# Moving the pad-row stores into the expert phase and reassigning the first landing credit

A Trainium2 kernel in raw Bass, reviewed for correctness before it was run.

## The reference

~~~python
import numpy as np
import jax
import jax.numpy as jnp
def _softmax(x, axis=-1):
    return jax.nn.softmax(x, axis=axis)
def _gelu(x):
    return jax.nn.gelu(x, approximate=True)
def _silu(x):
    return jax.nn.silu(x)
def _sigmoid(x):
    return jax.nn.sigmoid(x)
def _layernorm(x, axis=-1, eps=1e-05):
    m = jnp.mean(x, axis=axis, keepdims=True)
    v = jnp.var(x, axis=axis, keepdims=True)
    return (x - m) / jnp.sqrt(v + eps)
def _scatter_add(tgt, idx, src, axis=0):
    return tgt.at[idx].add(src)
def _segment_sum(src, seg, n):
    return jax.ops.segment_sum(src, seg, n)
kernel_name = 'mk_seq_preln_d1_jaxref_r4_292138'
def setup_inputs(seed: int=0):
    np.random.seed(seed)
    _w = jnp.asarray
    def _L0_attn_setup():
        import jax, jax.numpy as jnp
        import numpy as np
        DIM = 256
        N_HEADS = 16
        HEAD_DIM = DIM // N_HEADS
        D_LATENT = 64
        B, T = (1, 1024)
        key = jax.random.key(seed)
        ks = jax.random.split(key, 6)
        s = 0.02
        return {'x': jax.random.normal(ks[0], (B, T, DIM), dtype=jnp.float32), 'W_DKV': jax.random.normal(ks[1], (DIM, D_LATENT), dtype=jnp.float32) * s, 'W_UK': jax.random.normal(ks[2], (D_LATENT, DIM), dtype=jnp.float32) * s, 'W_UV': jax.random.normal(ks[3], (D_LATENT, DIM), dtype=jnp.float32) * s, 'W_UQ': jax.random.normal(ks[4], (DIM, DIM), dtype=jnp.float32) * s, 'W_O': jax.random.normal(ks[5], (DIM, DIM), dtype=jnp.float32) * s}
    _L0_attn_in = _L0_attn_setup()
    def _L0_ffn_setup():
        import jax, jax.numpy as jnp
        import numpy as np
        D_MODEL = 256
        D_FF = 512
        NUM_EXPERTS = 8
        TOP_K = 2
        BATCH, SEQ = (2, 512)
        key = jax.random.key(seed)
        ks = jax.random.split(key, 5)
        s = 0.02
        x = jax.random.normal(ks[0], (BATCH, SEQ, D_MODEL), jnp.float32)
        Wr = jax.random.normal(ks[1], (D_MODEL, NUM_EXPERTS), jnp.float32) * s
        temp = jnp.ones((1,), jnp.float32)
        W1 = jax.random.normal(ks[2], (NUM_EXPERTS, D_MODEL, 2 * D_FF), jnp.float32) * s
        b1 = jnp.zeros((NUM_EXPERTS, 2 * D_FF), jnp.float32)
        W2 = jax.random.normal(ks[3], (NUM_EXPERTS, D_FF, D_MODEL), jnp.float32) * s
        b2 = jnp.zeros((NUM_EXPERTS, D_MODEL), jnp.float32)
        return {'x': x, 'Wr': Wr, 'temp': temp, 'W1': W1, 'b1': b1, 'W2': W2, 'b2': b2}
    _L0_ffn_in = _L0_ffn_setup()
    _d = {'L0_attn_x': _L0_attn_in['x'], 'L0_attn_W_DKV': _L0_attn_in['W_DKV'], 'L0_attn_W_UK': _L0_attn_in['W_UK'], 'L0_attn_W_UV': _L0_attn_in['W_UV'], 'L0_attn_W_UQ': _L0_attn_in['W_UQ'], 'L0_attn_W_O': _L0_attn_in['W_O'], 'L0_ffn_Wr': _L0_ffn_in['Wr'], 'L0_ffn_temp': _L0_ffn_in['temp'], 'L0_ffn_W1': _L0_ffn_in['W1'], 'L0_ffn_b1': _L0_ffn_in['b1'], 'L0_ffn_W2': _L0_ffn_in['W2'], 'L0_ffn_b2': _L0_ffn_in['b2']}
    _x0 = _d['L0_attn_x']
    _d['L0_attn_x'] = jax.random.normal(jax.random.fold_in(jax.random.key(seed), 1), (4, 1024, 256), dtype=_x0.dtype)
    del _x0
    return _d
def reference(L0_attn_x, L0_attn_W_DKV, L0_attn_W_UK, L0_attn_W_UV, L0_attn_W_UQ, L0_attn_W_O, L0_ffn_Wr, L0_ffn_temp, L0_ffn_W1, L0_ffn_b1, L0_ffn_W2, L0_ffn_b2):
    def _L0_attn_ref(x, W_DKV, W_UK, W_UV, W_UQ, W_O):
        import jax, jax.numpy as jnp
        import numpy as np
        DIM = 256
        N_HEADS = 16
        HEAD_DIM = DIM // N_HEADS
        D_LATENT = 64
        B, T = (1, 1024)
        b, t, d = x.shape
        h, hd = (N_HEADS, HEAD_DIM)
        c_kv = x @ W_DKV
        k = (c_kv @ W_UK).reshape(b, t, h, hd)
        v = (c_kv @ W_UV).reshape(b, t, h, hd)
        q = (x @ W_UQ).reshape(b, t, h, hd)
        scale = 1.0 / jnp.sqrt(jnp.asarray(hd, x.dtype))
        scores = jnp.einsum('bqhd,bkhd->bhqk', q, k) * scale
        causal = jnp.tril(jnp.ones((t, t), dtype=bool))
        scores = jnp.where(causal, scores, jnp.asarray(-jnp.inf, scores.dtype))
        probs = jax.nn.softmax(scores, axis=-1)
        ctx = jnp.einsum('bhqk,bkhd->bqhd', probs, v).reshape(b, t, d)
        return ctx @ W_O
    def _L0_ffn_ref(x, Wr, temp, W1, b1, W2, b2):
        import jax, jax.numpy as jnp
        import numpy as np
        D_MODEL = 256
        D_FF = 512
        NUM_EXPERTS = 8
        TOP_K = 2
        BATCH, SEQ = (2, 512)
        B, S, D = x.shape
        xf = x.reshape(-1, D)
        logits = xf @ Wr / temp
        topw, topi = jax.lax.top_k(logits, TOP_K)
        topw = jax.nn.softmax(topw, axis=-1)
        out = jnp.zeros_like(xf)
        for e in range(NUM_EXPERTS):
            h = xf @ W1[e] + b1[e]
            a, g = jnp.split(h, 2, axis=-1)
            y = a * jax.nn.silu(g) @ W2[e] + b2[e]
            we = jnp.sum(jnp.where(topi == e, topw, 0.0), axis=-1, keepdims=True)
            out = out + y * we
        return out.reshape(B, S, D)
    x = L0_attn_x
    x = x + _L0_attn_ref(_layernorm(x, axis=-1), L0_attn_W_DKV, L0_attn_W_UK, L0_attn_W_UV, L0_attn_W_UQ, L0_attn_W_O)
    x = x + _L0_ffn_ref(_layernorm(x, axis=-1), L0_ffn_Wr, L0_ffn_temp, L0_ffn_W1, L0_ffn_b1, L0_ffn_W2, L0_ffn_b2)
    return x
_drawn_inputs = setup_inputs
def setup_inputs(seed=0):
    import zlib
    import numpy as np
    out = dict(_drawn_inputs(seed))
    spreads = {'L0_ffn_b1': (0.0, 0.8), 'L0_ffn_b2': (0.0, 0.8)}
    factors = {'L0_attn_W_DKV': 8.0,
     'L0_attn_W_UK': 8.0,
     'L0_attn_W_UV': 8.0,
     'L0_attn_W_UQ': 8.0,
     'L0_attn_W_O': 8.0,
     'L0_ffn_W1': 3.029,
     'L0_ffn_W2': 3.007}
    for name, (base, spread) in spreads.items():
        noise = np.random.default_rng([zlib.crc32(name.encode()), seed]).standard_normal(out[name].shape)
        drawn = base * np.exp(spread * noise) if base else spread * noise
        out[name] = jnp.asarray(drawn.astype(out[name].dtype))
    for name, factor in factors.items():
        out[name] = (out[name] * factor).astype(out[name].dtype)
    return out
~~~

## The kernel before

This version passed the check below.

Parts that the change does not touch are left out, as marked.

~~~python
import math
from contextlib import ExitStack
import concourse.bass as bass
from concourse import mybir
F32 = mybir.dt.float32
F32R = mybir.dt.float32r
BF16 = mybir.dt.bfloat16
I32 = mybir.dt.int32
ALU = mybir.AluOpType
ACT = mybir.ActivationFunctionType
AX = mybir.AxisListType
P = 128
BATCH, SEQ, D = 4, 1024, 256
NTOK = BATCH * SEQ
DC = D // P
LAT = 64
HEADS, HD = 16, 16
QUAD = 4
NQUAD = BATCH * HEADS // QUAD
CHUNK = 512
NCHUNK = NTOK // CHUNK
TPC = CHUNK // P
QT = SEQ // P
EPS = 1e-5
SCALE = HD ** -0.5
EXPERTS, TOP, FF = 8, 2, 512
FC = FF // P
PARTS = 3
RUNS = [(0, 0, 3), (3 * HD, 0, 2), (5 * HD, 0, 1)]
STACK = 6 * HD
MAXROWS = STACK + PARTS
MASKED = -3.0e38
LOW, HIGH = 16512, 229344
BYTES = {F32: 4, F32R: 4, I32: 4, BF16: 2}
# ... lines 35 to 50 left out
def project_phase(nc, block, life, dram, stacks, room, x, w_dkv, w_uk, w_uv, w_uq):
    with ExitStack() as ctx:
        def sb(name, shape, dt=F32):
            return room(name, shape, dt)
        def ps(name, shape, dt=F32):
            return ctx.enter_context(nc.psum_tensor(name, shape, dt))
        def sem(name):
            return life.enter_context(nc.semaphore(name))
# ... lines 59 to 226 left out
        def _(dve):
            def statistics(n, c):
                dve.wait_ge(x_ok[c], (rounds(n, c) + 1) * 16)
                dve.sem_inc(stats_turn, 1)
                for t in range(TPC):
                    last = nc.vector.bn_stats(stats[:, t, :], x_in[c][:, t, :])
                last.then_inc(stats_chain, 1)
                if not isinstance(n, int) or n >= 1:
                    dve.wait_ge(xn_ok, n)
                    dve.sem_inc(stats_turn, 1)
                dve.wait_ge(stats_chain, n + 1)
                dve.sem_inc(stats_turn, 1)
                for t in range(TPC):
                    last = nc.vector.bn_aggr(mean_var[:, t, :], stats[:, t, :])
# ... lines 241 to 260 left out
            for p in range(2):
                for s in range(2):
                    dve.sem_inc(part_out[s][p], 16)
                dve.sem_inc(v_st[p], 16)
            for s in range(2):
                dve.sem_inc(rest_ok[s], 1)
            dve.sem_inc(v_ok, 1)
            statistics(0, 0)
            normalise(0, 0)
# ... lines 270 to 316 left out
RING = 4
EARLY_STACKS = 2
STACKS_AT = 5
LOADS = 2 * len(RUNS)
HALF = 512
PER_HALF = HALF // P
UNITS = QT + PER_HALF
TOTAL = NQUAD * UNITS
PER_QUAD = UNITS * QUAD
PROB_BLOCKS = [(0, 0), (3, 0), (1, 0), (2, 0), (0, 1), (7, 1), (1, 1), (6, 1), (2, 1), (5, 1), (3, 1), (4, 1)]
MAX_BLOCKS = [(4, 0), (2, 0), (5, 0), (6, 1), (3, 0), (0, 0), (7, 1), (4, 1), (6, 0), (1, 0), (7, 0), (5, 1)]
HALF_DONE = [max(u for u, (_, half) in enumerate(PROB_BLOCKS) if half == h) + 1 for h in range(2)]
STACKS_BYTES = 2048 + 2 * 2048 + 2 * 4096 + 2 * RING * 8192 + 256
ATTENTION_BYTES = 42304
class Stacks:
    def __init__(self, nc, life, sb, dram):
# ... lines 333 to 342 left out
        self.const0 = life.enter_context(nc.semaphore("b_const0"))
        self.const_ok = life.enter_context(nc.semaphore("b_const_ok"))
        self.ones_ok = life.enter_context(nc.semaphore("b_ones_ok"))
        self.ok = [life.enter_context(nc.semaphore(f"b_stack_ok{w}")) for w in range(RING)]
        self.v_ok = [life.enter_context(nc.semaphore(f"b_v_in_ok{w}")) for w in range(2)]
# ... lines 348 to 360 left out
    EARLY_ONES, ONES = 2, 2 + RING
# ... lines 362 to 373 left out
W_RING = 4
W1_COLS = DC * 2 * FF
W_COLS = W1_COLS + FC * D
PIECE = 256
PIECES = W_COLS // PIECE
W_ORDER = (3, 4, 5, 6, 7, 2, 0, 1)
W_STAGES = 3
W_KEPT = EXPERTS - W_STAGES
W_LOAD_AT = (1, 2, 4, 6, 7, 9, 10, 12)
W_STORE_AT = (4, 6, 8, 9, 11)
SPLIT_FIRST, SPLIT_UNITS = UNITS, 20
class Weights:
    def __init__(self, nc, life, room, dram, w1, w2):
# ... lines 387 to 389 left out
        self.raw_ok = [life.enter_context(nc.semaphore(f"w_raw_ok{n}")) for n in range(W_STAGES)]
        self.stored = [life.enter_context(nc.semaphore(f"w_stored{n}")) for n in range(W_STAGES)]
        self.high_ok = life.enter_context(nc.semaphore("w_high_ok"))
        self.split_ok = life.enter_context(nc.semaphore("w_split_ok"))
        self.parts_in = [life.enter_context(nc.semaphore(f"w_parts_in{n}")) for n in range(2)]
# ... lines 395 to 439 left out
def attention_phase(nc, block, life, dram, stacks, projected, room, banks, route, weights):
    NM, NS = 4, 3
    NP = 16
    LEAD = UNITS + 4
    COMBINE_STEPS = 5
    TURN = 2
    LAG = 2
    HT = QUAD * QT
    DIAGONALS = QUAD * QT
# ... lines 449 to 460 left out
    def sem(name):
        return life.enter_context(nc.semaphore(name))
# ... lines 463 to 716 left out
BT = SEQ // P
REGION = NTOK + P
ROW_W, ROW_ID, ROW = D, D + 1, D + 2
SLOT_TILES = (TOP * NTOK + EXPERTS * (P - 1)) // P
ROW_BUFS = 6
SLOT_UNROLL = 2 * ROW_BUFS
SLOT_LEAD = 2 + (SLOT_TILES - 2) % SLOT_UNROLL
AHEAD = 3
TABLE = SLOT_TILES + AHEAD
SPARE = TABLE - TOP * NTOK // P
AHEAD_OF = 1
SEGMENTS = EXPERTS + 1
MOST = NTOK // P
OUT_ROWS = NTOK + P
PAIRS = BT // 2
SCALES = DC * SEQ // CHUNK
BIG = 3.0e38
# ... lines 734 to 738 left out
NARROW = [(kind, b, t) for kind, b in (("project", 0), ("turn", 0), ("project", 1)) for t in range(PAIRS)]
INVERT_AT = (9 * UNITS + PER_HALF, 13 * UNITS + PER_HALF)
ROOT_AT = TOTAL - 12
POWER_AT = TOTAL - 6
SCATTER_AT = range(TOTAL - 6, TOTAL - 2)
class Route:
    def __init__(self, nc, life, early, freed, low, bias, banks, dram, x, w_o, w_r, temp, b_dram, weights, loaded,
                 second_row, out):
        def sem(name):
            return life.enter_context(nc.semaphore(name))
# ... lines 749 to 764 left out
        self.second_row = [low("c_second_row0", [P, BT, ROW]), second_row]
        self.pad_row = low("r_pad_row", [P, ROW])
        self.ident = early("m_ident", [P, P])
        self.tile_expert = early("m_tile_expert", [1, TABLE], I32)
# ... lines 769 to 853 left out
        self.slot_ok = sem("r_slot_ok")
        self.first_in_slot = two(sem, "r_first_in_slot")
        self.second_in_slot = sem("r_second_in_slot")
        self.second_ok = sem("r_second_ok")
        self.pad_row_ok = sem("r_pad_row_ok")
        self.pad_slot_ok = sem("r_pad_slot_ok")
        self.spare_st = sem("r_spare_st")
        self.tables_ok = sem("r_tables_ok")
    def follow(self, turn_bank, prob_sc_ok, prob_ok, pv_ok, max_done, rows_ok, v_aug_ok, acc_out, ctx_st):
        self.prob_sc_ok, self.prob_ok, self.pv_ok, self.max_done = prob_sc_ok, prob_ok, pv_ok, max_done
        self.rows_ok, self.v_aug_ok, self.acc_out, self.ctx_st = rows_ok, v_aug_ok, acc_out, ctx_st
        self.ring = [self.banks[n] for n in range(4) if n != turn_bank]
        self.router_ps = [self.banks[n][:, 0:3 * EXPERTS * BT].rearrange("p (k n) -> p k n", k=3)
                          for n in (turn_bank, 6)]
        self.wide = self.ring + [self.banks[4]]
        self.turn_ps = [self.banks[5], self.banks[7]]
    def load_den(self, sp, b):
        if b >= 2:
            sp.wait_ge(self.inv_den_ok, b - 1)
        sp.dma_start(self.den_in[b % 2][:], self.dram["den"][b * HEADS:(b + 1) * HEADS, :].rearrange(
            "h (t n) -> (h t) n", n=P)).then_inc(self.den_in_ok[b % 2], 16)
    def store_inverse(self, sp, b):
        sp.wait_ge(self.inv_den_ok, b + 1)
        sp.dma_start(self.dram["inv"][b * HEADS:(b + 1) * HEADS, :].rearrange("h (t n) -> (h t) n", n=P),
                     self.inv_den[:]).then_inc(self.inv_den_st, 16)
    def load_scale(self, sp, b):
        sp.wait_ge(self.inv_den_st, 16 * (b + 1))
        if b:
            sp.wait_ge(self.heads_ok, b * SCALES)
        for c in range(DC):
            of = self.dram["inv"][b * HEADS + c * P // HD:b * HEADS + (c + 1) * P // HD, :]
            sp.dma_start(self.scale[:, c, :], of.unsqueeze(1).to_broadcast([P // HD, HD, SEQ])).then_inc(
                self.scale_in_ok, 16)
    def load_heads(self, sp, b):
        if b:
            sp.wait_ge(self.proj_ok, b * PAIRS)
        context = self.dram["ctx"].rearrange("g (q s) n -> s (g q) n", s=2)[0]
        sp.dma_start(self.heads[:], context[b * D:(b + 1) * D, :].rearrange("(c p) n -> p c n", p=P)).then_inc(
            self.heads_in_ok, 16)
    def load_x(self, sp, b):
        x = self.sources[0]
        if b >= 2:
            sp.wait_ge(self.x2_st[b % 2], 16 * (b // 2))
            sp.wait_ge(self.xn_ok, (b - 1) * PAIRS)
        sp.dma_start(self.x2[b % 2][:], x[b * SEQ:(b + 1) * SEQ, :].rearrange("(t p) d -> p t d", p=P)).then_inc(
            self.x_in_ok[b % 2], 16)
    def store_x2(self, sp, b):
        sp.wait_ge(self.x2_ok, (b + 1) * PAIRS)
        sp.dma_start(self.out[b * SEQ:(b + 1) * SEQ, :].rearrange("(t p) d -> p t d", p=P),
                     self.x2[b % 2][:]).then_inc(self.x2_st[b % 2], 16)
    def denominators(self, sp, b):
        for p in range(2):
            sp.wait_ge(self.ctx_st[p], 32 * 2 * (b + 1))
        self.load_den(sp, b)
    def sync_first(self, sp):
        _, w_o, w_r, temp, _ = self.sources
        sp.wait_ge(self.prob_sc_ok, PER_QUAD * (NQUAD - 3))
        self.load_heads(sp, 0)
        sp.wait_ge(self.prob_sc_ok, PER_QUAD * (NQUAD - 2))
        self.load_scale(sp, 0)
        self.load_x(sp, 0)
        sp.dma_start(self.wr[:], w_r.rearrange("(c p) n -> p c n", p=P)).then_inc(self.small_in, 16)
        sp.dma_start(self.temp_in[:], temp.rearrange("(o n) -> o n", o=1).to_broadcast([P, 1])).then_inc(
            self.small_in, 16)
        sp.wait_ge(self.v_aug_ok, NQUAD)
        sp.dma_start(self.wo[:], w_o.rearrange("(c p) n -> p c n", p=P)).then_inc(self.small_in, 16)
        self.load_x(sp, 1)
    def sync_second(self, sp):
        self.load_scale(sp, 1)
        self.load_heads(sp, 1)
        self.store_inverse(sp, 2)
        self.store_x2(sp, 0)
        self.load_x(sp, 2)
    def sync_third(self, sp):
        self.load_scale(sp, 2)
        self.load_heads(sp, 2)
        self.store_x2(sp, 1)
    def sync(self, sp):
        b_dram = self.sources[4]
        nc, dram, pad_row = self.nc, self.dram, self.pad_row
        self.load_den(sp, 3)
        self.store_inverse(sp, 3)
        self.load_scale(sp, 3)
        self.load_heads(sp, 3)
        self.load_x(sp, 3)
        self.store_x2(sp, 2)
        for layer in range(2):
            self.weights.load_parts(sp, W_STAGES, layer)
        sp.wait_ge(self.pad_row_ok, 1)
        sp.dma_start(self.out[NTOK:OUT_ROWS, :], pad_row[:, 0:D]).then_inc(self.spare_st, 16)
        for n in range(SPARE):
            first = EXPERTS * REGION + n * P
            sp.dma_start(dram["rows"][first:first + P, :], pad_row[:]).then_inc(self.spare_st, 16)
        self.store_x2(sp, 3)
        sp.wait_ge(self.second_in_slot, 16 * BT * 2)
        for e in range(EXPERTS):
            for n in range(2):
                sp.dma_start(self.bias[n][:, e, :], b_dram[n][e:e + 1, :].to_broadcast(
                    [P, b_dram[n].shape[1]])).then_inc(self.loaded, 16)
        sp.wait_ge(self.pad_slot_ok, 1)
        for e in range(EXPERTS):
            first = sp.value_load(self.pad_slot[0:1, e:e + 1], min_val=0, max_val=EXPERTS * REGION - P)
            sp.dma_start(dram["rows"][bass.ds(first, P), :], pad_row[:]).then_inc(self.spare_st, 16)
    def rows_written(self, eng, batches):
        for p in range(2):
            eng.wait_ge(self.first_in_slot[p], 16 * BT * ((batches + 1 - p) // 2))
        eng.wait_ge(self.second_in_slot, 16 * BT * batches)
    def pads_written(self, eng):
        eng.wait_ge(self.spare_st, 16 * (1 + SPARE + EXPERTS))
    def tokens_written(self, eng):
        for p in range(2):
            eng.wait_ge(self.x2_st[p], 16 * BATCH // 2)
    def constants(self, pool):
        nc = self.nc
        for tile, value in ((self.ident, 0.0), (self.before, 1.0), (self.ones, 1.0), (self.start, 0.0),
                            (self.ones_row, 1.0), (self.minus_half, -0.5)):
            nc.gpsimd.memset(tile[:], value).then_inc(self.zeroed, 1)
        pool.wait_ge(self.zeroed, 6)
        nc.gpsimd.affine_select(out=self.ident[:], in_=self.ident[:], compare_op=ALU.not_equal, fill=1.0, base=0,
                                pattern=[[-1, P]], channel_multiplier=1).then_inc(self.const_ok, 1)
        nc.gpsimd.affine_select(out=self.before[:], in_=self.before[:], compare_op=ALU.is_gt, fill=0.0, base=0,
                                pattern=[[1, P]], channel_multiplier=-1).then_inc(self.const_ok, 1)
        for tile, pattern, base0, by in ((self.order, [[0, BT], [-1, EXPERTS]], EXPERTS, 0),
                                         (self.token_f, [[P, BT]], 0, 1),
                                         (self.tile_index, [[1, TABLE]], 0, 0),
                                         (self.region, [[REGION, EXPERTS]], 0, 0),
                                         (self.apart[:, 0:1], [[0, 1]], -AHEAD_OF * REGION, 0),
                                         (self.apart[:, 1:SEGMENTS], [[0, EXPERTS]], REGION, 0)):
            nc.gpsimd.iota(tile[:], pattern, base=base0, channel_multiplier=by,
                           allow_small_or_imprecise_dtypes=True).then_inc(self.const_ok, 1)
    def inverse_root(self, pool):
        nc, var_eps, root, newton = self.nc, self.var_eps, self.root, self.newton
        pool.wait_ge(self.mean_var_ok, 1)
        nc.gpsimd.tensor_scalar(var_eps[:], self.mean_var[:, :, 1], EPS, None, ALU.add).then_inc(self.root_chain, 1)
        pool.wait_ge(self.root_chain, 1)
        nc.gpsimd.tensor_tensor(root[:], var_eps[:], self.minus_half[:], ALU.pow).then_inc(self.root_chain, 1)
        pool.wait_ge(self.root_chain, 2)
        nc.gpsimd.tensor_tensor(newton[:], root[:], root[:], ALU.mult).then_inc(self.root_chain, 1)
        pool.wait_ge(self.root_chain, 3)
        nc.gpsimd.tensor_tensor(newton[:], newton[:], var_eps[:], ALU.mult).then_inc(self.root_chain, 1)
        pool.wait_ge(self.root_chain, 4)
        nc.gpsimd.tensor_scalar(newton[:], newton[:], -0.5, 1.5, ALU.mult, ALU.add).then_inc(self.root_chain, 1)
        pool.wait_ge(self.root_chain, 5)
        nc.gpsimd.tensor_tensor(self.rstd[:], root[:], newton[:], ALU.mult).then_inc(self.rstd_ok, 1)
    def scatter(self, pool, b, k, row, done, these=range(BT)):
        pool.wait_ge(self.slot_ok, TOP * b + k + 1)
        for t in these:
            to = bass.IndirectOffsetOnAxis(ap=self.slot[b % 2][:, k, t:t + 1], axis=0)
            self.nc.gpsimd.indirect_dma_start(out=self.dram["rows"], out_offset=to, in_=row[:, t, :],
                                              in_offset=None).then_inc(done, 16)
    def first_scatter(self, pool, these):
        self.scatter(pool, 0, 0, self.first_row[0], self.first_in_slot[0], these)
    def gpsimd(self, pool):
        nc, pad_row = self.nc, self.pad_row
        pool.wait_ge(self.first_in_slot[0], 16 * BT)
        nc.gpsimd.tensor_copy(self.first_row[0][:, :, ROW_W], self.second_weight[0][:]).then_inc(self.second_ok, 1)
        pool.wait_ge(self.second_ok, 1)
        self.scatter(pool, 0, 1, self.first_row[0], self.second_in_slot)
        for p in range(2):
            pool.wait_ge(self.ctx_st[p], 32 * (NQUAD // 2))
        nc.gpsimd.memset(pad_row[:], 0.0).then_inc(self.zeroed, 1)
        pool.wait_ge(self.zeroed, 7)
        nc.gpsimd.iota(pad_row[:, ROW_ID:ROW].bitcast(I32), [[0, 1]], base=NTOK,
                       channel_multiplier=1).then_inc(self.pad_row_ok, 1)
        for b in range(1, BATCH):
            self.scatter(pool, b, 0, self.first_row[b % 2], self.first_in_slot[b % 2])
            second_row = self.second_row[b == 1]
            pool.wait_ge(self.second_in_slot, 16 * BT * b)
            nc.gpsimd.tensor_copy(second_row[:, :, ROW_W], self.second_weight[b % 2][:]).then_inc(self.second_ok, 1)
            nc.gpsimd.tensor_copy(second_row[:, :, ROW_ID].bitcast(I32), self.token_id[b % 2][:]).then_inc(
                self.second_ok, 1)
            pool.wait_ge(self.second_ok, 2 * b + 1)
            pool.wait_ge(self.copy_ok, b)
            self.scatter(pool, b, 1, second_row, self.second_in_slot)
    def invert(self, dve, b):
        dve.wait_ge(self.den_in_ok[b % 2], 16 * (b // 2 + 1))
        if b:
            dve.wait_ge(self.inv_den_st, 16 * b)
        self.nc.vector.reciprocal(self.inv_den[:], self.den_in[b % 2][:]).then_inc(self.inv_den_ok, 1)
    def vector(self, dve):
        nc = self.nc
        done = [0]
        top, one_hot, rank, key = self.top, self.one_hot, self.rank, self.key
        start, base, place, running = self.start, self.base, self.place, self.running
        def then(ins):
            done[0] += 1
            ins.then_inc(self.step, 1)
            dve.wait_ge(self.step, done[0])
        def wide(ap, n=EXPERTS):
            return ap.unsqueeze(2).to_broadcast([P, ap.shape[1], n])
        def scale_heads(b):
            dve.wait_ge(self.heads_in_ok, 16 * (b + 1))
            dve.wait_ge(self.scale_in_ok, 16 * DC * (b + 1))
            for k in range(SCALES):
                half = slice(k // DC * CHUNK, (k // DC + 1) * CHUNK)
                nc.vector.tensor_tensor(self.heads[:, k % DC, half], self.heads[:, k % DC, half],
                                        self.scale[:, k % DC, half], ALU.mult).then_inc(self.heads_ok, 1)
        def residual(b):
            x2 = self.x2[b % 2]
# ... lines 1053 to 1176 left out
        def tables():
# ... lines 1178 to 1210 left out
            nc.vector.tensor_tensor(self.tile_row[:], self.row_of_tile[:], tile_f[0:1, :],
                                    ALU.add).then_inc(self.tables_ok, 1)
            dve.wait_ge(self.tables_ok, 1)
        dve.wait_ge(self.const_ok, 8)
        scale_heads(0)
# ... lines 1216 to 1348 left out
                              stop=True).then_inc(self.counts_ok, 1)
    def between(self, pe, slot):
        if slot in PROJECT_0:
            self.project(pe, 0, PROJECT_0.index(slot))
        if slot in TURN_0:
            self.turn(pe, 0, TURN_0.index(slot))
        if slot in ROUTER_0:
            self.router(pe, 0, ROUTER_0.index(slot))
        if slot == COUNT_0:
            self.counts(pe, 0)
        if slot in PROJECT_1:
            self.project(pe, 1, PROJECT_1.index(slot))
    def tensor(self, pe):
        pe.wait_ge(self.prob_ok, TOTAL * QUAD)
        pe.wait_ge(self.acc_out[1], NQUAD)
        for t in range(PAIRS):
            self.project(pe, 2, t)
        for t in range(PAIRS + 1):
            if t < PAIRS:
                self.turn(pe, 1, t)
            if t:
                self.router(pe, 1, t - 1)
        self.counts(pe, 1)
        for t in range(PAIRS):
            self.project(pe, 3, t)
        for t in range(PAIRS + 1):
            if t < PAIRS:
                self.turn(pe, 2, t)
            if t:
                self.router(pe, 2, t - 1)
        self.turn(pe, 3, 0)
        self.turn(pe, 3, 1)
        self.counts(pe, 2)
        for t in range(PAIRS):
            self.router(pe, 3, t)
            if t + 2 < PAIRS:
                self.turn(pe, 3, t + 2)
        self.counts(pe, 3)
def expert_phase(nc, block, life, route, weights, dram, room, banks, bias, loaded, out):
    def sb(name, shape, dt=F32):
        return room(name, shape, dt)
    def sem(name):
        return life.enter_context(nc.semaphore(name))
    ident, tile_expert, tile_row = route.ident, route.tile_expert, route.tile_row
    U, B = SLOT_UNROLL, ROW_BUFS
    LOOPS = (SLOT_TILES - SLOT_LEAD) // U
    rows = [sb(f"e_rows{n}", [P, ROW]) for n in range(B)]
    rowsT = [[sb(f"e_rowsT_{part}{n}", [P, D], F32R) for n in range(2)] for part in ("hi", "lo")]
    g_sum = [sb(f"e_g_sum{n}", [P, FF]) for n in range(2)]
    gate = [sb(f"e_gate{n}", [P, FF]) for n in range(2)]
    hidden = [sb(f"e_hidden{n}", [P, FF]) for n in range(2)]
    hiddenT = [[sb(f"e_hiddenT_{part}{n}", [P, FF], F32R) for n in range(2)] for part in ("hi", "lo")]
    token = [sb(f"e_token{n}", [P, 1], I32) for n in range(B)]
    y = [sb(f"e_y{n}", [P, D]) for n in range(B)]
    rowsT_ps = banks[0][:, 0:D]
    hiddenT_ps = banks[1]
    a_ps, g_ps = banks[2:4], banks[4:6]
    y_ps = [bank[:, 0:D] for bank in banks[6:8]]
    rows_ok = [sem(f"e_rows_ok{n}") for n in range(B)]
    rowsT_ps_ok = sem("e_rowsT_ps_ok")
    rowsT_hi_ok = sem("e_rowsT_hi_ok")
    rowsT_ok = sem("e_rowsT_ok")
    g_ok = sem("e_g_ok")
    a_ok = sem("e_a_ok")
    g_sum_ok = sem("e_g_sum_ok")
    a_sum_ok = sem("e_a_sum_ok")
    y_sum_ok = sem("e_y_sum_ok")
    gate_ok = sem("e_gate_ok")
    hidden_ok = sem("e_hidden_ok")
    hiddenT_ps_ok = sem("e_hiddenT_ps_ok")
    hiddenT_hi_ok = sem("e_hiddenT_hi_ok")
    hiddenT_ok = sem("e_hiddenT_ok")
    y_ps_ok = sem("e_y_ps_ok")
    y_ok = sem("e_y_ok")
    turn = sem("e_turn")
    added = [sem(f"e_added{n}") for n in range(2)]
    landed = sem("e_landed")
    load_turn = sem("e_load_turn")
    w1_ready = sem("e_w1_ready")
    w2_ready = sem("e_w2_ready")
    def steps(eng, step):
        for n in range(SLOT_LEAD):
            step(n, n, n)
        with eng.Fori(0, LOOPS) as it:
            for t in range(SLOT_LEAD, SLOT_LEAD + U):
                step(it * U + t, t, None)
        for n in range(SLOT_TILES, SLOT_TILES + 3):
            step(n, n, n)
    def cycle(n, c, back=0, of=B):
        if isinstance(n, int):
            return (n - back) // of
        return (n - c) // of + (c - back) // of
    def entry(table, n):
        return table[0:1, n:n + 1] if isinstance(n, int) else table[0:1, bass.ds(n, 1)]
    @block.sync
    def _(sp):
        def done(e):
            n = e - W_RING + 1
            return sp.value_load(route.tiles_done[0:1, n:n + 1], min_val=0, max_val=SLOT_TILES)
        sp.wait_ge(route.tables_ok, 1)
        sp.sem_inc(landed, 1)
        sp.wait_ge(weights.split_ok, EXPERTS * PIECES)
        sp.wait_ge(weights.parts_in[0], 32)
        sp.sem_inc(w1_ready, W_RING)
        sp.wait_ge(weights.parts_in[1], 32)
        sp.sem_inc(w2_ready, W_RING)
        route.rows_written(sp, BATCH - 1)
        sp.sem_inc(landed, 1)
        route.rows_written(sp, BATCH)
        route.pads_written(sp)
        sp.sem_inc(landed, 1)
        for e in range(W_RING, EXPERTS):
            sp.wait_ge(a_ok, done(e) + 1)
            weights.load_parts(sp, e, 0)
            if e == EXPERTS - 1:
                sp.wait_ge(y_ps_ok, done(W_RING) + 1)
                weights.load_parts(sp, W_RING, 1)
            sp.wait_ge(weights.parts_in[0], 32 * (e - W_RING + 2))
            sp.sem_inc(w1_ready, 1)
        for e in range(W_RING, EXPERTS):
            if e > W_RING:
                sp.wait_ge(y_ps_ok, done(e) + 1)
                weights.load_parts(sp, e, 1)
            sp.wait_ge(weights.parts_in[1], 32 * (e - W_RING + 2))
            sp.sem_inc(w2_ready, 1)
    @block.gpsimd
    def _(pool):
        def add(n, c):
            looped = not isinstance(n, int)
            if looped or n >= 3:
                fresh = pool.value_load(entry(route.fresh, n), min_val=0, max_val=16)
            pool.wait_ge(y_ok, n + 1 + B)
            pool.sem_inc(turn, 1)
            if looped or n >= 2:
                pool.wait_ge(added[c % 2], cycle(n, c, 0, 2) * 16)
                pool.sem_inc(turn, 1)
            if looped or n >= 3:
                pool.wait_ge(added[(c - 1) % 2], cycle(n, c, 1, 2) * 16 + fresh)
                pool.sem_inc(turn, 1)
            elif n >= 1:
                pool.wait_ge(added[(n - 1) % 2], 16)
                pool.sem_inc(turn, 1)
            nc.gpsimd.indirect_dma_start(
                out=out, out_offset=bass.IndirectOffsetOnAxis(ap=token[c % B][:], axis=0), in_=y[c % B][:],
                in_offset=None, compute_op=ALU.add).then_inc(added[c % 2], 16)
        pool.wait_ge(route.tables_ok, 1)
        route.tokens_written(pool)
        route.pads_written(pool)
        for n in range(SLOT_LEAD):
            add(n, n)
        with pool.Fori(0, LOOPS) as it:
            for c in range(SLOT_LEAD, SLOT_LEAD + U):
                add(it * U + c, c)
        for n in range(2):
            pool.wait_ge(added[n], (SLOT_TILES - n + 1) // 2 * 16)
    @block.vector
    def _(dve):
        dve.sem_inc(y_ok, B)
        dve.wait_ge(loaded, 16 * 2 * EXPERTS)
        def rows_rest(n, c):
            dve.wait_ge(rowsT_hi_ok, n + 1)
            nc.vector.tensor_tensor(rowsT[1][c % 2][:], rowsT_ps, rowsT[0][c % 2][:].bitcast(F32),
                                    ALU.subtract).then_inc(rowsT_ok, 1)
        kept = {}
        def expert_of(n, c):
            if c not in kept:
                kept[c] = dve.value_load(entry(tile_expert, n), min_val=0, max_val=EXPERTS - 1)
            return kept[c]
        def bias_of(expert, layer, first, width):
            return bias[layer][:, bass.ds(expert, 1), first:first + width].rearrange("p e n -> p (e n)")
        def gated(n, c):
            expert = expert_of(n, c)
            dve.wait_ge(g_ok, n + 1)
            nc.vector.tensor_tensor(g_sum[c % 2][:], g_ps[c % 2][:], bias_of(expert, 0, FF, FF),
                                    ALU.add).then_inc(g_sum_ok, 1)
            dve.wait_ge(a_ok, n + 2)
            nc.vector.tensor_tensor(hidden[c % 2][:], a_ps[c % 2][:], bias_of(expert, 0, 0, FF),
                                    ALU.add).then_inc(a_sum_ok, 1)
            dve.wait_ge(a_sum_ok, n + 1)
            dve.wait_ge(gate_ok, n + 1)
            nc.vector.tensor_tensor(hidden[c % 2][:], hidden[c % 2][:], gate[c % 2][:],
                                    ALU.mult).then_inc(hidden_ok, 1)
        def hidden_rest(n, c):
            dve.wait_ge(hiddenT_hi_ok, n + 1)
            nc.vector.tensor_tensor(hiddenT[1][c % 2][:], hiddenT_ps[:], hiddenT[0][c % 2][:].bitcast(F32),
                                    ALU.subtract).then_inc(hiddenT_ok, 1)
        def biased(n, c):
            expert = expert_of(n, c)
            if not isinstance(n, int) or n >= B:
                dve.wait_ge(added[(c - B) % 2], (cycle(n, c, B, 2) + 1) * 16)
            nc.vector.tensor_copy(token[c % B][:], rows[c % B][:, ROW_ID:ROW].bitcast(I32))
            dve.wait_ge(y_ps_ok, n + 2)
            nc.vector.tensor_tensor(y[c % B][:], y_ps[c % 2], bias_of(expert, 1, 0, D),
                                    ALU.add).then_inc(y_sum_ok, 1)
        def step(n, c, value):
            if c == SLOT_LEAD:
                kept.clear()
            if value is None or 3 <= n < SLOT_TILES + 3:
                biased(n - 3, c - 3)
            kept.pop(c - 3, None)
            if value is None or 2 <= n < SLOT_TILES + 2:
                hidden_rest(n - 2, c - 2)
            if value is None or n + 1 < SLOT_TILES:
                rows_rest(n + 1, c + 1)
            if value is None or n < SLOT_TILES:
                gated(n, c)
        rows_rest(0, 0)
        steps(dve, step)
    @block.scalar
    def _(act):
        def load(n, c):
            act.wait_ge(y_ok, n + 1)
            level = act.value_load(entry(route.tile_level, n), min_val=1, max_val=3)
            act.wait_ge(landed, level)
            act.sem_inc(load_turn, 1)
            row = act.value_load(entry(tile_row, n), min_val=0, max_val=EXPERTS * REGION + (SPARE - 1) * P)
            act.dma_start(rows[c % B][:], dram["rows"][bass.ds(row, P), :]).then_inc(rows_ok[c % B], 16)
        def rows_high(n, c):
            act.wait_ge(rowsT_ps_ok, n + 1)
            if not isinstance(n, int) or n >= 2:
                act.wait_ge(a_ok, n)
            nc.scalar.activation(rowsT[0][c % 2][:], rowsT_ps, ACT.Copy).then_inc(rowsT_hi_ok, 1)
        def silu(n, c):
            act.wait_ge(g_sum_ok, n + 1)
            nc.scalar.activation(gate[c % 2][:], g_sum[c % 2][:], ACT.Silu).then_inc(gate_ok, 1)
        def hidden_high(n, c):
            act.wait_ge(hiddenT_ps_ok, n + 1)
            if not isinstance(n, int) or n >= 2:
                act.wait_ge(y_ps_ok, n)
            nc.scalar.activation(hiddenT[0][c % 2][:], hiddenT_ps[:], ACT.Copy).then_inc(hiddenT_hi_ok, 1)
        def weighted(n, c):
            act.wait_ge(y_sum_ok, n + 1)
            nc.scalar.activation(y[c % B][:], y[c % B][:], ACT.Copy,
                                 scale=rows[c % B][:, ROW_W:ROW_W + 1]).then_inc(y_ok, 1)
        def step(n, c, value):
            if value is None or 2 <= n < SLOT_TILES + 2:
                hidden_high(n - 2, c - 2)
            if value is None or n + 1 < SLOT_TILES:
                rows_high(n + 1, c + 1)
            if value is None or 3 <= n < SLOT_TILES + 3:
                weighted(n - 3, c - 3)
            if value is None or n + AHEAD < TABLE:
                load(n + AHEAD, c + AHEAD)
            if c == 0:
                route.last_copy(act)
            if value is None or n < SLOT_TILES:
                silu(n, c)
        act.wait_ge(route.tables_ok, 1)
        route.rows_written(act, BATCH - 2)
        route.tokens_written(act)
        for n in range(AHEAD):
            load(n, n)
        rows_high(0, 0)
        steps(act, step)
        for n in range(SLOT_TILES, TABLE):
            act.wait_ge(rows_ok[n % B], (n // B + 1) * 16)
    @block.tensor
    def _(pe):
# ... lines 1607 to 1662 left out
        def step(n, c, value):
# ... lines 1664 to 1671 left out
            if value is None or 1 <= n <= SLOT_TILES:
                hidden_turned(n - 1, c - 1)
        pe.sem_inc(a_ok, 1)
        pe.sem_inc(y_ps_ok, 1)
        pe.wait_ge(route.tables_ok, 1)
        rows_turned(0, 0)
        steps(pe, step)
def build(nc, x, w_dkv, w_uk, w_uv, w_uq, w_o, w_r, temp, w1, b1, w2, b2, out):
    dram = {
        "q_parts": nc.dram_tensor("q_parts", [DC, PARTS, P, NTOK], BF16).ap(),
        "k_parts": nc.dram_tensor("k_parts", [DC, PARTS, P, NTOK], BF16).ap(),
        "v": nc.dram_tensor("v_rows", [NTOK, D], F32).ap(),
        "ctx": nc.dram_tensor("ctx_cols", [NQUAD, P, SEQ], F32).ap(),
        "den": nc.dram_tensor("ctx_dens", [BATCH * HEADS, SEQ], F32).ap(),
        "inv": nc.dram_tensor("ctx_invs", [BATCH * HEADS, SEQ], F32).ap(),
        "w_parts": nc.dram_tensor("w_parts", [W_KEPT, 2, P, W_COLS], F32).ap(),
        "rows": nc.dram_tensor("slot_rows", [EXPERTS * REGION + SPARE * P, ROW], F32).ap(),
    }
    x = x.rearrange("b t d -> (b t) d")
    with ExitStack() as life:
# ... lines 1692 to 1696 left out
        loaded = life.enter_context(nc.semaphore("loaded"))
# ... lines 1698 to 1706 left out
        banks = [life.enter_context(nc.psum_tensor(f"bank{n}", [P, HALF], F32)) for n in range(8)]
# ... lines 1708 to 1718 left out
_INS = ["L0_attn_x", "L0_attn_W_DKV", "L0_attn_W_UK", "L0_attn_W_UV", "L0_attn_W_UQ", "L0_attn_W_O", "L0_ffn_Wr",
        "L0_ffn_temp", "L0_ffn_W1", "L0_ffn_b1", "L0_ffn_W2", "L0_ffn_b2"]
def kernel(**inputs):
# ... lines 1722 to 1726 left out
    for name in _INS:
        a = _np.ascontiguousarray(inputs[name])
        arrays[f"in_{name}"] = a
        args.append(nc.dram_tensor(f"in_{name}", a.shape, mybir.dt.from_np(a.dtype), kind="ExternalInput").ap())
    args.append(nc.dram_tensor("out_dram", (OUT_ROWS, D), F32, kind="ExternalOutput").ap())
# ... lines 1732 to 1735 left out
~~~

## The change

The sync engine used to store the eight per-expert pad blocks, then wait for the tile tables, and only then release the first level of row loads in the expert phase. The change moves the pad stores into `store_pads`, called after the second landing level is released. The vector engine now gives the first level as it enters the expert phase. Weight release and the early row loads therefore no longer queue behind pad stores that only the last level needs.

~~~diff
--- before.py
+++ after.py
@@ -949,8 +949,10 @@
         for e in range(EXPERTS):
             for n in range(2):
                 sp.dma_start(self.bias[n][:, e, :], b_dram[n][e:e + 1, :].to_broadcast(
                     [P, b_dram[n].shape[1]])).then_inc(self.loaded, 16)
+    def store_pads(self, sp):
+        dram, pad_row = self.dram, self.pad_row
         sp.wait_ge(self.pad_slot_ok, 1)
         for e in range(EXPERTS):
             first = sp.value_load(self.pad_slot[0:1, e:e + 1], min_val=0, max_val=EXPERTS * REGION - P)
             sp.dma_start(dram["rows"][bass.ds(first, P), :], pad_row[:]).then_inc(self.spare_st, 16)
@@ -1444,17 +1446,16 @@
     def _(sp):
         def done(e):
             n = e - W_RING + 1
             return sp.value_load(route.tiles_done[0:1, n:n + 1], min_val=0, max_val=SLOT_TILES)
-        sp.wait_ge(route.tables_ok, 1)
-        sp.sem_inc(landed, 1)
         sp.wait_ge(weights.split_ok, EXPERTS * PIECES)
         sp.wait_ge(weights.parts_in[0], 32)
         sp.sem_inc(w1_ready, W_RING)
         sp.wait_ge(weights.parts_in[1], 32)
         sp.sem_inc(w2_ready, W_RING)
         route.rows_written(sp, BATCH - 1)
         sp.sem_inc(landed, 1)
+        route.store_pads(sp)
         route.rows_written(sp, BATCH)
         route.pads_written(sp)
         sp.sem_inc(landed, 1)
         for e in range(W_RING, EXPERTS):
@@ -1503,8 +1504,9 @@
             pool.wait_ge(added[n], (SLOT_TILES - n + 1) // 2 * 16)
     @block.vector
     def _(dve):
         dve.sem_inc(y_ok, B)
+        dve.sem_inc(landed, 1)
         dve.wait_ge(loaded, 16 * 2 * EXPERTS)
         def rows_rest(n, c):
             dve.wait_ge(rowsT_hi_ok, n + 1)
             nc.vector.tensor_tensor(rowsT[1][c % 2][:], rowsT_ps, rowsT[0][c % 2][:].bitcast(F32),
~~~

## The check

The check is the build for the chip, then a run in the instruction-level simulator with its race detector on. The run must end, and the outputs must be finite and agree with the reference within bounds. The ways it can end:

A. it passes
B. a data race: two accesses to the same memory (SBUF, PSUM or DRAM) that nothing orders, a PSUM bank conflict among them
C. a semaphore race: a wait that different increments can meet, or an increment or clear that is not ordered with a wait and can change what the wait sees
D. deadlock or hang: instructions wait on each other for ever, whether the build finds the cycle, the simulator stops, or the run times out
E. NaN or inf turns up in an output or on the way
F. wrong values: finite, but they differ from the reference by more than the check allows
G. a read of memory that was never written or still holds another tile's data, or an access out of bounds
H. the build refuses the kernel: no space, an operand or instruction that the hardware rules do not allow, or a check of the builder such as low-precision accumulation
I. the chip stops the program with an error

## The review, before the run

**Pad counts.** `SLOT_TILES` is 71, `TABLE` 74 and `SPARE` 10. `pads_written` waits for 16 * (1 + 10 + 8) = 304. `Route.sync` still issues 11 stores (176) and `store_pads` issues 8 (128). `spare_st` is waited on only at its full total, so the order of its DMAs does not matter. Safe.

**Pad data.** `pad_row` was already being read by in-flight DMAs during the expert phase, because only `pads_written` waited for them. The pad blocks start past each expert's last row. Tiles of level 1 or 2 hold only rows of earlier batches, so their loads do not touch the pads. Level 3 still follows `route.pads_written(sp)`.

**`pad_slot`.** SP reads it behind `sp.wait_ge(self.pad_slot_ok, 1)`. The reads now overlap expert work, where before they preceded every row load. That is harmless unless its bytes are shared with an expert tile. The allocation is not shown; a small residual risk.

**`tiles_done` without `sp.wait_ge(route.tables_ok, 1)`.** The read in `done(e)` comes after `rows_written(sp, BATCH)`, which needs `second_in_slot` at 16*8*4 = 512. The last scatter needs `copy_ok` at 3. That copy appears to be `route.last_copy(act)`, which ACT runs in step 0, after its own `act.wait_ge(route.tables_ok, 1)`. The tables are therefore ordered before SP reads `tiles_done`. Safe.

**Deadlock.** SP's first `landed` increment needs the split weights, the loaded parts and the rows of batches 0 to 2 (`first_in_slot` at 256 and 128, `second_in_slot` at 384). None of these needs an expert tile or a Pool add. Pool waits for the pads before its adds, and SP reaches `store_pads` without those adds. The loads ACT issues before `last_copy` wait for no more than before. No new cycle found.

**`landed`, the least trusted place.** Before, SP made all three increments in program order, so each value named one event. Now `dve.sem_inc(landed, 1)` gives one and SP gives two.

SP's first increment follows `route.rows_written(sp, BATCH - 1)`, which depends on DVE work for batches 0 to 2. The DVE increment comes after all of `route.vector`, tables included. With SP's tables wait removed, nothing orders the two. SP may raise `landed` to 1 before DVE does, or after.

ACT's `load(0)` to `load(2)` run `act.wait_ge(landed, level)`. At level 1, either DVE's increment or SP's first can meet that wait. The preceding `act.wait_ge(y_ok, n + 1)` does not help, because DVE raises `y_ok` before `landed`. ACT may pass the `y_ok` wait while DVE's `landed` increment is still outstanding.

The values stay correct. Level 1 is covered by ACT's own `rows_written(act, BATCH - 2)`.

For level 2, SP's second increment follows DVE's. In step 0, ACT's `rows_high(1, 1)` needs the next transpose in the single `rowsT_ps` bank. That transpose should wait for DVE's `rows_rest(0, 0)`, which follows the DVE increment, and `last_copy` comes after that. So a count of 2 means DVE plus SP's first, and a count of 3 means all. No stale row is read.

A detector that requires each wait to name its increments would still report the level 1 wait. The earlier code is strict here. `y_ok` also has two writers, but ACT's increments follow DVE's credit through `y_sum_ok`. `added`, `x2_st` and `first_in_slot` are split by parity. The new credit copies the `y_ok` idiom without its ordering.

**Numerics, shapes, build.** No arithmetic, shape, dtype or PSUM use changes. The `store_pads` body is the moved code with its own locals.

The main doubt is whether the detector reports an ambiguous wait whose data effect is benign.

A 0.36, B 0.06, C 0.48, D 0.04, E 0.01, F 0.02, G 0.02, H 0.01, I 0.00

Forecast: C

## The result

The version failed with a semaphore race.

~~~text
SemaphoreRace: Activation (I-14013) waits for semaphore $238 e_landed >= 1, which can be met by SP (I-12043) (incremented it to 1) and also by DVE (I-12847) (incremented it to 2): on hardware the wait may pass after either.
~~~

## The repair

A later version passed the same check. Against the failing version:

~~~diff
--- before.py
+++ after.py
@@ -1441,18 +1441,19 @@
             return (n - back) // of
         return (n - c) // of + (c - back) // of
     def entry(table, n):
         return table[0:1, n:n + 1] if isinstance(n, int) else table[0:1, bass.ds(n, 1)]
     @block.sync
     def _(sp):
         def done(e):
             n = e - W_RING + 1
             return sp.value_load(route.tiles_done[0:1, n:n + 1], min_val=0, max_val=SLOT_TILES)
+        sp.sem_inc(landed, 1)
         sp.wait_ge(weights.split_ok, EXPERTS * PIECES)
         sp.wait_ge(weights.parts_in[0], 32)
         sp.sem_inc(w1_ready, W_RING)
         sp.wait_ge(weights.parts_in[1], 32)
         sp.sem_inc(w2_ready, W_RING)
         route.rows_written(sp, BATCH - 1)
         sp.sem_inc(landed, 1)
         route.store_pads(sp)
         route.rows_written(sp, BATCH)
@@ -1499,19 +1500,18 @@
             add(n, n)
         with pool.Fori(0, LOOPS) as it:
             for c in range(SLOT_LEAD, SLOT_LEAD + U):
                 add(it * U + c, c)
         for n in range(2):
             pool.wait_ge(added[n], (SLOT_TILES - n + 1) // 2 * 16)
     @block.vector
     def _(dve):
         dve.sem_inc(y_ok, B)
-        dve.sem_inc(landed, 1)
         dve.wait_ge(loaded, 16 * 2 * EXPERTS)
         def rows_rest(n, c):
             dve.wait_ge(rowsT_hi_ok, n + 1)
             nc.vector.tensor_tensor(rowsT[1][c % 2][:], rowsT_ps, rowsT[0][c % 2][:].bitcast(F32),
                                     ALU.subtract).then_inc(rowsT_ok, 1)
         kept = {}
         def expert_of(n, c):
             if c not in kept:
                 kept[c] = dve.value_load(entry(tile_expert, n), min_val=0, max_val=EXPERTS - 1)
~~~

## Which parts matter

Each of these was run through the same check:

- only the part of the repair at lines 1450 to 1450 (from `sp.wait_ge(weights.split_ok, EXPERTS * PIECES)`) of the failing version: failed with a semaphore race, as before
- only the part of the repair at lines 1508 to 1508 (from `dve.sem_inc(landed, 1)`) of the failing version: deadlocked ("DeadlockException: Deadlock detected! / simulate(): machine quiescent with 15 timeline(s) still parked — deadlock: /   core 0 I-11165: parked on SemWait { wait: SyncWait { sync_type: semaphore, id: 178, ant_name: Some("c_copy_ok"), wait_mode: sem_ge_imm, wait_value: Some(3), wait_reg: None }, receive_overhead_ns: 8 }")

## Why

**The fault.** The semaphore `landed` tells ACT, by its value, which rows may be loaded. Before the change all three increments came from SP: one after `sp.wait_ge(route.tables_ok, 1)`, one after `route.rows_written(sp, BATCH - 1)`, one after `route.pads_written(sp)`. SP's program order gave each value one meaning.

The change deletes SP's first increment and adds `dve.sem_inc(landed, 1)` at DVE's entry to the expert phase. SP keeps two. SP's first remaining increment waits for the split weights, the loaded parts and the rows of batches 0 to 2. DVE's increment comes after DVE's routing work and its tables. SP's chain does not wait for that point, and DVE does not wait for SP's increment before giving its own.

**How the message comes about.** ACT's `load` does `act.wait_ge(landed, level)`, and `level` can be 1. In the simulated run SP reached its increment first ("incremented it to 1") and DVE came second ("incremented it to 2"). The opposite order was equally allowed, so a wait for 1 could be met by either engine.

The preceding `act.wait_ge(y_ok, n + 1)` does not settle it. DVE raises `y_ok` one line before it raises `landed`, so ACT can pass the first while the second is outstanding. ACT's own wait on `tables_ok` is also met before DVE's increment.

**The repair.** It has two parts, and the part runs show that both are needed.

- Adding `sp.sem_inc(landed, 1)` at the top of SP's block, with DVE's increment kept, still fails with a semaphore race. Two engines still feed the semaphore. There are also four increments, so by counting, SP's first two plus DVE's could reach 3 before the last rows and pads are written.
- Removing DVE's increment alone leaves two increments, and the run deadlocks. By code order, ACT runs `load(0)` to `load(2)`, then in step 0 `rows_high(1, 1)` and `load(3)`, and only then `route.last_copy(act)`. Pool's wait for `c_copy_ok` at 3 matches `pool.wait_ge(self.copy_ok, b)` with b = 3, which precedes Pool's last scatter. SP's second increment follows `rows_written(sp, BATCH)`, which needs that scatter. If one of the first four loads has level 2, ACT parks with `landed` at 1, and the ring ACT, Pool, SP, ACT closes.

The reading of the deadlock is an inference. The body of `last_copy`, the level table and the other parked waits are not printed. Level 3 among those four loads is unlikely, because the passing versions would then close the same ring.

**Cure or silence.** With both parts, all three increments again come from SP in program order, so each value names one event. That removes the ambiguity itself. No wrong data was shown in the failing version, so there is no demonstrated corruption to cure.

**What has nothing to do with it.** The split into `store_pads` and its later call stay in the passing version. SP's wait on `tables_ok` is not restored either. Restoring it in the failing version (not run) would not order the two increments, since DVE raises `tables_ok` before `landed`.

## On a chip

By counting, no harm appears: a value of 2 always contains SP's first increment in the failing version, a value of 3 contains all three, and level 1 is covered by ACT's own waits on `tables_ok` and `rows_written(act, BATCH - 2)`. So only the checker seems to object. This rests on the shown code, with the computation of `tile_level` left out, and no chip run is shown.

## The review in hindsight

The review chose C and named the cause. The deciding step was comparing the sources of the increments before and after: "Now `dve.sem_inc(landed, 1)` gives one and SP gives two", followed by "nothing orders the two". It then closed the likely escape by noting that "DVE raises `y_ok` before `landed`". The tool's message names the same wait, the same two engines and the order in which SP comes first.

One step was weaker than it needed to be. For level 2 it argued through the `rowsT_ps` bank that the transpose "should wait for DVE's `rows_rest(0, 0)`", which leans on TensorE lines that are left out. To rule out a stale row, counting is enough: DVE gives only one increment and SP's two are in order, so any value of 2 already includes SP's first.

The 0.36 left on a pass came from the data effect being benign, and that did not matter to the check.

## What to carry to other kernels

When a semaphore's value stands for a stage of progress, list every increment by engine before and after a change. If one increment moves to another engine, look for a wait that orders it against the remaining ones; a credit given just before it on a different semaphore does not cover it. The Trainium skill's page "Trainium Architecture — The Big Picture" says that engines run in parallel and synchronise only through semaphores, so without a wait between them one engine's program order says nothing about another's. Here moving the credit back took both edits: adding SP's increment alone left the race, and removing DVE's alone deadlocked.
